# A change to a kernel

A Trainium2 kernel in raw Bass. Each change is traced through the code before it is run; then its result is given, and at the end why.

## The inputs

The reference program's inputs, by name, type and shape:

~~~text
L0_attn_x: float32 [4, 1024, 128]
L0_attn_w_q: float32 [128, 128]
L0_attn_w_k: float32 [128, 128]
L0_attn_w_v: float32 [128, 128]
L0_attn_w_o: float32 [128, 128]
L0_ffn_Wqkv: float32 [6, 128, 3072]
L0_ffn_q_scale: float32 [6, 64]
L0_ffn_k_scale: float32 [6, 64]
L0_ffn_Wo: float32 [6, 1024, 128]
L0_ffn_ln_g: float32 [6, 128]
L0_ffn_ln_b: float32 [6, 128]
L0_ffn_W1: float32 [6, 128, 682]
L0_ffn_b1: float32 [6, 682]
L0_ffn_W2: float32 [6, 341, 128]
L0_ffn_b2: float32 [6, 128]
~~~

## The kernel

This version passes the check below. Parts that the changes do not touch are left out, as marked.

~~~python
import numpy as np
import concourse.bass as bass
from concourse import mybir
from contextlib import ExitStack
F32 = mybir.dt.float32
BF16 = mybir.dt.bfloat16
ACT = mybir.ActivationFunctionType
ALU = mybir.AluOpType
AX = mybir.AxisListType
B, S, D = 4, 1024, 128
P = 128
T = S // P
CH = 512
C = S // CH
HA, DA = 16, 8
SCALE_A = 1.0 / float(np.sqrt(DA))
TERMS_Q = [0, 0, 1, 1, 0, 2]
TERMS_K = [0, 1, 0, 1, 2, 0]
HALF_TAKEN = (1, 4, 6)
SHIFT_ROW = 96
EPS = 1e-5
L, HB, DB, WIN = 6, 16, 64, 32
NP = HB // 2
SPAN = P + WIN
# ... lines 25 to 32 left out
def branch_a(nc, x, wA, cA, ident_d, causal_d, o_scr, xnt_scr, part_scr, m_scr):
    with ExitStack() as ctx:
        sb = lambda n, s, d=F32: ctx.enter_context(nc.sbuf_tensor(n, s, d))
        ps = lambda n: ctx.enter_context(nc.psum_tensor(n, [P, S], F32))
        sem = lambda n: ctx.enter_context(nc.semaphore(n))
        ident = sb("a_ident", [P, P])
        w = sb("a_w", [P, 5 * D])
        causal = sb("a_causal", [P, P])
        rope = sb("a_rope", [P, 2, S])
        xtok = sb("a_xtok", [P, T, D])
        xc = sb("a_xc", [P, T, D])
        sq = sb("a_sq", [P, T, D])
        mean, var, rstd = sb("a_mean", [P, T]), sb("a_var", [P, T]), sb("a_rstd", [P, T])
        std = sb("a_std", [P, T])
        xn = sb("a_xn", [P, T, D])
        xnt = sb("a_xnt", [P, S])
        cosq = sb("a_cosq", [P, 2, S])
        sinq = sb("a_sinq", [P, 2, S])
        rest = sb("a_rest", [P, 2, S])
        parts = sb("a_parts", [P, 2, 3, S], BF16)
        v = sb("a_v", [P, T, D])
        qs = sb("a_qstack", [P, HA * S], BF16)
        ks = sb("a_kstack", [P, HA * S], BF16)
        negm = sb("a_negm", [P, HA * T])
# ... lines 57 to 63 stand in the diff
        rec = sb("a_rec", [64, 2, CH])
        oh = sb("a_oh", [64, 2, CH])
        banks = [ps(f"a_ps{i}") for i in range(4)]
        const_in, w_in = sem("a_const_in"), sem("a_w_in")
        x_in, xnt_saved = sem("a_x_in"), sem("a_xnt_saved")
        zeroed = sem("a_zeroed")
        ln = sem("a_ln")
        std_done = sem("a_std_done")
        transposed, xnt_ready = sem("a_transposed"), sem("a_xnt_ready")
        proj, rot = sem("a_proj"), sem("a_rot")
        v_proj, v_ready = sem("a_v_proj"), sem("a_v_ready")
        rotated = sem("a_rotated")
        split = sem("a_split")
        parts_out, stacks_in = sem("a_parts_out"), sem("a_stacks_in")
        guard, guard_max = sem("a_guard"), sem("a_guard_max")
        low_ready, larger_ready, halved = sem("a_low_ready"), sem("a_larger_ready"), sem("a_halved")
        m_trans, m_ready = sem("a_m_trans"), sem("a_m_ready")
        m_out, m_in = sem("a_m_out"), sem("a_m_in")
        scored, exped, masked, summed = sem("a_scored"), sem("a_exped"), sem("a_masked"), sem("a_summed")
        vh_ready, recd = sem("a_vh_ready"), sem("a_recd")
        normed = [sem("a_normed0"), sem("a_normed1")]
        o_saved = [sem("a_o_saved0"), sem("a_o_saved1")]
        block = ctx.enter_context(nc.Block())
        NDMA_STACK = 16 * 2 * len(TERMS_Q)
        @block.sync
        def _(sp):
            for started in (xnt_saved, parts_out, m_out, o_saved[0], o_saved[1],):
                sp.nop().then_inc(started, 1)
            sp.dma_start(ident[:, :], ident_d).then_inc(const_in, 16)
            sp.dma_start(causal[:, :], causal_d).then_inc(const_in, 16)
            sp.dma_start(rope[:, :, :], cA).then_inc(const_in, 16)
            sp.dma_start(w[:, :], wA).then_inc(w_in, 16)
            with sp.Fori(0, B) as b:
                sp.wait_ge(ln, 1 + 7 * b)
                sp.dma_start(xtok[:, :, :], x[b].rearrange("(t p) d -> p t d", p=P)).then_inc(x_in, 16)
                sp.wait_ge(xnt_ready, b + 1)
                sp.dma_start(xnt_scr[b], xnt[:, :]).then_inc(xnt_saved, 16)
                for side in range(2):
                    sp.wait_ge(split, 6 * b + 5 + side)
                    sp.dma_start(part_scr[side].rearrange("t p n -> p t n"), parts[:, side, :, :]).then_inc(parts_out, 16)
                sp.wait_ge(parts_out, 1 + 32 * b + 32)
                sp.wait_ge(zeroed, 5)
                for stack, side, terms in ((qs, 0, TERMS_Q), (ks, 1, TERMS_K)):
                    for t, part in enumerate(terms):
                        sp.dma_start(stack[DA * t:DA * t + DA, :].rearrange("r (h n) -> r h n", h=HA),
                                     part_scr[side, part].rearrange("(h r) n -> r h n", r=DA)).then_inc(stacks_in, 16)
                sp.wait_ge(m_ready, b + 1)
                sp.dma_start(m_scr, negmt[:, :]).then_inc(m_out, 16)
                sp.wait_ge(m_out, 1 + 16 * b + 16)
# ... lines 113 to 157 stand in the diff
                dve.nop().then_inc(started, 1)
            dve.nop().then_inc(larger_ready, 4)
            with dve.Fori(0, B) as b:
                dve.wait_ge(x_in, 16 * b + 16)
                dve.wait_ge(transposed, 1 + b)
                n = 7 * b
                bc = lambda t: t[:, :].rearrange("p (t o) -> p t o", o=1).broadcast_to([P, T, D])
                nc.vector.tensor_reduce(mean[:, :], xtok[:, :, :], axis=AX.X, op=ALU.add).then_inc(ln, 1)
                dve.wait_ge(ln, 1 + n + 1)
                nc.vector.tensor_scalar(mean[:, :], mean[:, :], 1.0 / D, None, ALU.mult).then_inc(ln, 1)
                dve.wait_ge(ln, 1 + n + 2)
                nc.vector.tensor_tensor(xc[:, :, :], xtok[:, :, :], bc(mean), ALU.subtract).then_inc(ln, 1)
                dve.wait_ge(ln, 1 + n + 3)
                nc.vector.tensor_tensor(sq[:, :, :], xc[:, :, :], xc[:, :, :], ALU.mult).then_inc(ln, 1)
                dve.wait_ge(ln, 1 + n + 4)
                nc.vector.tensor_reduce(var[:, :], sq[:, :, :], axis=AX.X, op=ALU.add).then_inc(ln, 1)
                dve.wait_ge(ln, 1 + n + 5)
                nc.vector.tensor_scalar(var[:, :], var[:, :], 1.0 / D, EPS, ALU.mult, ALU.add).then_inc(ln, 1)
                dve.wait_ge(std_done, b + 1)
                nc.vector.reciprocal(rstd[:, :], std[:, :]).then_inc(ln, 1)
                dve.wait_ge(ln, 1 + n + 7)
                nc.vector.tensor_tensor(xn[:, :, :], xc[:, :, :], bc(rstd), ALU.mult).then_inc(recd, 1)
                dve.wait_ge(transposed, 1 + b + 1)
                dve.wait_ge(xnt_saved, 1 + 16 * b)
                nc.vector.tensor_copy(xnt[:, :], banks[0][:, :]).then_inc(xnt_ready, 1)
                dve.wait_ge(const_in, 48)
                for side in range(2):
                    for k, dst in ((0, cosq), (1, sinq)):
                        n4 = 2 * side + k
                        dve.wait_ge(proj, 8 * b + 2 * n4 + 2)
                        nc.vector.tensor_tensor(dst[:, side, :], banks[(n4 + 1) % 4][:, :], rope[:, k, :],
# ... lines 189 to 211 stand in the diff
                with dve.Fori(0, HA // 2) as hh:
# ... lines 213 to 219 stand in the diff
                        dve.wait_ge(o_saved[par], 1 + 32 * g)
                        nc.vector.tensor_tensor(oh[:, par, :], acc[0:64, 0:CH], rec[:, par, :], ALU.mult).then_inc(normed[par], 1)
        @block.scalar
        def _(act):
            with act.Fori(0, B) as b:
                act.wait_ge(ln, 1 + 7 * b + 6)
                nc.scalar.activation(std[:, :], var[:, :], ACT.Sqrt).then_inc(std_done, 1)
                nc.scalar.preload_act_table_set("exp_and_others")
                for part in range(3):
                    for side in range(2):
                        if part == 0:
                            act.wait_ge(parts_out, 1 + 32 * b)
                        act.wait_ge(rotated, 6 * b + 2 * part + side + 1)
                        nc.scalar.activation(parts[:, side, part, :], rest[:, side, :], ACT.Copy).then_inc(split, 1)
                act.wait_ge(v_proj, b + 1)
                nc.scalar.activation(v[:, :, :], banks[0][:, :].rearrange("p (t d) -> p t d", t=T), ACT.Copy).then_inc(v_ready, 1)
                with act.Fori(0, HA) as h:
                    g = b * HA + h
                    for qt in range(T):
                        act.wait_ge(guard, 8 * g + qt + 1)
                        act.wait_ge(larger_ready, 8 * g + qt + 1)
                        c0 = CH if qt in HALF_TAKEN else 0
                        nc.scalar.activation(low[:, qt % 4, c0:S], banks[qt % 4][:, c0:S], ACT.Copy).then_inc(low_ready, 1)
                with act.Fori(0, HA) as h:
# ... lines 244 to 256 stand in the diff
                pe.wait_ge(recd, b * (HA + 1) + 1)
                for t in range(T):
                    last = nc.tensor.transpose(banks[0][:, t * P:(t + 1) * P], xn[:, t, :], ident[:, :])
                last.then_inc(transposed, 1)
                pe.wait_ge(xnt_ready, b + 1)
                for n in range(4):
                    for c in range(C):
                        nc.tensor.matmul(banks[(n + 1) % 4][:, c * CH:(c + 1) * CH], w[:, n * D:(n + 1) * D],
                                         xnt[:, c * CH:(c + 1) * CH], start=True, stop=True).then_inc(proj, 1)
                pe.wait_ge(rot, 4 * b + 4)
                for t in range(T):
                    last = nc.tensor.matmul(banks[0][:, t * P:(t + 1) * P], xnt[:, t * P:(t + 1) * P],
                                            w[:, 4 * D:5 * D], start=True, stop=True)
                last.then_inc(v_proj, 1)
                with pe.Fori(0, HA) as h:
                    g = b * HA + h
                    pe.wait_ge(zeroed, 5)
                    pe.wait_ge(v_ready, b + 1)
                    pe.wait_ge(stacks_in, NDMA_STACK * (b + 1))
                    for qt in range(T):
                        pe.wait_ge(larger_ready, 8 * g + qt + 1)
                        for c in range(C):
                            last = nc.tensor.matmul(banks[qt % 4][:, c * CH:(c + 1) * CH],
# ... lines 280 to 327 stand in the diff
        ps = lambda n: ctx.enter_context(nc.psum_tensor(n, [P, S], F32))
        sem = lambda n: ctx.enter_context(nc.semaphore(n))
        base = sb("base", [P, 4, S])
        table = sb("table", [P, 4, S])
        consts = sb("consts", [P, CONSTS])
        ident, mean_w = (consts[:, i * P:(i + 1) * P] for i in range(2))
        headsum = consts[:, 2 * P:2 * P + 32]
        cmask = consts[:, 2 * P + 32:2 * P + 32 + 3 * SPAN].rearrange("p (m n) -> p m n", m=3)
        mask = sb("mask", [P, 3, 2, SPAN], BF16)
        identb = sb("identb", [P, P], BF16)
        onesb = sb("onesb", [P, P], BF16)
        zerob = sb("zerob", [P, P], BF16)
        wo_a = sb("wo_a", [P, D])
        wqk, wv, wo = sb("wqk", [P, 2 * P]), sb("wv", [P, P]), sb("wo", [P, D])
        w1, w2 = sb("w1", [P, 2 * DIP]), sb("w2", [P, NJ, D])
        scales, par = sb("scales", [P, 4]), sb("par", [P, 9])
        xa, xb = sb("xa", [P, S + 1]), sb("xb", [P, S + 1])
# ... lines 345 to 348 left out
        qp = sb("qp", [P, 2, S + WIN])
        kk = sb("kk", [P, S])
        qpb = sb("qpb", [P, 2, S + WIN], BF16)
        kb = sb("kb", [P, WIN + S], BF16)
        negm = sb("negm", [P, T, 2])
        dm = sb("dm", [P, 2, S + WIN], BF16)
        va = sb("va", [P, T, 2, P])
        vnext = sb("vnext", [P, T, P])
        prob = sb("prob", [P, T, 2, SPAN])
        rec, lnden, ot = sb("rec", [P, 2, CH]), sb("lnden", [P, 2, CH]), sb("ot", [P, S])
        xcen, xsq, lnvar, rstd, xm, xnn = (t[:, 0:C, :].rearrange("p c n -> p (c n)")
                                           for t in (rcos, sq, raw, swp, rsin, rsum))
        hid = raw_swp[:, 0:NJ * C, :].rearrange("p (j c) n -> p j (c n)", j=NJ)
        gate = sb("gate", [P, 2, CH])
        xtok, oa, yout = sb("xtok", [P, T, D]), sb("oa", [P, S]), sb("yout", [P, T, D])
        epsc = sb("epsc", [P, 2])
        pq, pS, po, py = (ps(n) for n in ("pq", "pS", "po", "py"))
        bank = lambda t, i: t[:, i * CH:(i + 1) * CH]
        const_in, base_in, woa_in = sem("const_in"), sem("base_in"), sem("woa_in")
# ... lines 368 to 373 left out
        raw_ready, swapped, rotated = sem("raw_ready"), sem("swapped"), sem("rotated")
# ... lines 375 to 382 left out
        scored, exped, valued = sem("scored"), sem("exped"), sem("valued")
# ... lines 384 to 389 left out
        block = ctx.enter_context(nc.Block())
        proj_bank = lambda n: bank((pq, po)[n // 2], n % 2)
        QK_BLOCKS = [(0, 0, 64), (1, 64, 128)]
        def units(eng, first, second, middle, last, before, after, batch_start, batch_end):
            with eng.Fori(0, B) as b:
                batch_start(b)
                with eng.Fori(0, L) as l:
# ... lines 397 to 400 left out
                    with eng.Fori(2, NP) as i:
                        middle(f * NP + i)
                    last(f, f * NP + NP, l)
                    after(b, l, f)
                batch_end(b)
        @block.sync
        def _(sp):
            for started in (out_saved, swapped, rinv_in):
                sp.nop().then_inc(started, 1)
            sp.dma_start(consts[:, :], cM).then_inc(const_in, 16)
# ... lines 411 to 413 left out
            def load_qk(pair):
                sp.dma_start(wqk[:, :], w_pair[pair, :, 0:2 * P]).then_inc(wqk_in, 16)
            def load_v(pair):
                sp.dma_start(wv[:, :], w_pair[pair, :, 2 * P:3 * P]).then_inc(wv_in, 16)
            def load_wo(v, pair):
                sp.wait_ge(wo_done, 1 + v)
                sp.dma_start(wo[:, :], w_oB[pair]).then_inc(wo_in, 16)
# ... lines 421 to 431 left out
            with sp.Fori(0, B) as b:
                sp.wait_ge(fin, 1 + b)
                for lo, hi, off in ((0, 64, 0), (64, 128, 1)):
                    sp.dma_start(xa[lo:hi, off:off + S], xnt_scr[b, lo:hi, :]).then_inc(xs_in, 16)
                sp.dma_start(oa[:, :], o_scr[b]).then_inc(oa_in, 16)
                sp.wait_ge(fin_sum, 1 + b)
                sp.dma_start(xtok[:, :, :], x[b].rearrange("(t p) d -> p t d", p=P)).then_inc(xtok_in, 16)
                with sp.Fori(0, L) as l:
# ... lines 440 to 451 left out
                    sp.dma_start(par[:, :], par_d[l, :, 4:13]).then_inc(ffw_in, 16)
                    sp.dma_start(w1[:, :], w_1[l]).then_inc(ffw_in, 16)
                    sp.dma_start(w2[:, :, :], w_2[l].rearrange("(j p) d -> p j d", p=P)).then_inc(ffw_in, 16)
                    with sp.Fori(1, NP - 1) as i:
# ... lines 456 to 467 left out
            sp.wait_ge(out_saved, 1 + 16 * B)
        @block.gpsimd
        def _(pool):
            for started in (rot_sum, v_placed):
                pool.nop().then_inc(started, 1)
# ... lines 473 to 481 left out
            def add_rotated(u):
                for j in range(4):
                    pool.wait_ge(rotated, 1 + 8 * u + 4 + j + 1)
                    if j == 0:
                        pool.wait_ge(qk_ready, 1 + 6 * u)
                    nc.gpsimd.tensor_tensor(rsum[:, j, :], rcos[:, j, :], rsin[:, j, :], ALU.add).then_inc(rot_sum, 1)
            def diagonals(v):
                for part in range(2):
                    tiles = slice(part * T // 2, (part + 1) * T // 2)
# ... lines 491 to 493 left out
                    for h in range(2):
                        nc.gpsimd.tensor_tensor(dm[:, h, part * CH:(part + 1) * CH].rearrange("p (t n) -> p t n", n=P),
                                                identb[:, :].rearrange("p (o n) -> p o n", o=1).broadcast_to([P, T // 2, P]),
                                                negm[:, tiles, h:h + 1].broadcast_to([P, T // 2, P]),
                                                ALU.mult).then_inc(diag_ready, 1)
            def place_v(u):
                pool.wait_ge(act_read, 1 + ACT_ITEMS * u + ACT_ITEMS)
                for h in range(2):
                    if h == 0:
                        pool.wait_ge(valued, 1 + 2 * u)
                    ins = nc.gpsimd.tensor_tensor(va[:, :, h, h * DB:(h + 1) * DB], vnext[:, :, h * DB:(h + 1) * DB],
                                                  onesb[:, 0:DB].rearrange("p (o n) -> p o n", o=1).broadcast_to([P, T, DB]),
                                                  ALU.mult)
# ... lines 507 to 516 left out
        @block.vector
        def _(dve):
            for started in (fin_sum, xa_ready, dve_read, o_ready, qk_ready, rotated):
                dve.nop().then_inc(started, 1)
            dve.wait_ge(const_in, 16)
# ... lines 522 to 526 left out
            def rotate(u, which, start=None):
# ... lines 528 to 530 left out
                for j in range(4):
# ... lines 532 to 535 left out
                    elif j == 0:
                        dve.wait_ge(swapped, 1 + 64 * u + 64)
                    k, c = j % 2, j // 2
                    nc.vector.tensor_tensor(dst[:, j, :], src[:, j, :], table[:, 2 * k + which, c * CH:(c + 1) * CH],
                                            ALU.mult).then_inc(rotated, 1)
            def maxima(v):
                for qt in range(T):
                    dve.wait_ge(guard, T * v + qt + 1)
                    nc.vector.tensor_reduce(negm[:, qt, :], bank(pS, qt % 2)[:, 0:2 * SPAN].rearrange("p (h n) -> p h n", h=2),
                                            axis=AX.X, op=ALU.max, negate=True).then_inc(negm_ready, 1)
            def divide(v, half):
                src = (pq, po)[half]
                cols = slice(half * CH, (half + 1) * CH)
                dve.wait_ge(rec_ready, 2 * v + half + 1)
                nc.vector.tensor_tensor(ot[0:64, cols], src[0:64, 0:CH], rec[0:64, half, :], ALU.mult)
                nc.vector.tensor_tensor(ot[64:128, cols], src[64:128, CH:2 * CH], rec[64:128, half, :],
                                        ALU.mult).then_inc(o_ready, 1)
            def normalise(u, items):
                for j in items:
                    c = j // 2
                    if j == 1:
                        dve.wait_ge(rinv_in, 1 + 16 * BCAST * (u + 1))
                        dve.wait_ge(rot_sum, 1 + 4 * u + 4)
                        dve.wait_ge(scored, 1 + T * u)
                    if j % 2 == 0:
                        for h, lo, hi in QK_BLOCKS:
                            nc.vector.tensor_tensor(qp[lo:hi, h, c * CH:(c + 1) * CH], rsum[lo:hi, j, :],
                                                    rinv[lo:hi, j, :], ALU.mult).then_inc(qk_ready, 1)
                    else:
                        nc.vector.tensor_tensor(kk[:, c * CH:(c + 1) * CH], rsum[:, j, :], rinv[:, j, :],
                                                ALU.mult).then_inc(qk_ready, 1)
# ... lines 567 to 583 left out
            def last(f, u, l):
# ... lines 585 to 587 left out
            def after(b, l, f):
                dve.wait_ge(wo_done, 1 + NP * f + NP)
                for c in range(C):
                    for lo, hi, off in ((0, 64, 0), (64, 128, 1)):
                        cols = slice(c * CH + off, (c + 1) * CH + off)
                        ins = nc.vector.tensor_tensor(xb[lo:hi, cols], py[lo:hi, c * CH:(c + 1) * CH], xa[lo:hi, cols], ALU.add)
                ins.then_inc(xb_ready, 1)
                dve.wait_ge(xb_ready, f + 1)
                for c in range(C):
                    dve.wait_ge(f_mean, C * f + c + 1)
                    nc.vector.tensor_tensor(xcen[:, c * CH:(c + 1) * CH], xb[:, c * CH:(c + 1) * CH], bank(pq, c),
                                            ALU.subtract).then_inc(f_cen, 1)
                for c in range(C):
                    dve.wait_ge(f_rstd, C * f + c + 1)
                    if c == 0:
                        dve.wait_ge(f_cen, C * f + C)
                    nc.vector.tensor_tensor(xm[:, c * CH:(c + 1) * CH], xcen[:, c * CH:(c + 1) * CH],
                                            rstd[:, c * CH:(c + 1) * CH], ALU.mult).then_inc(f_xm, 1)
                for n in range(C * NJ):
                    c, j = n // NJ, n % NJ
                    dve.wait_ge(f_gate, C * NJ * f + n + 1)
                    nc.vector.scalar_tensor_tensor(hid[:, j, c * CH:(c + 1) * CH], (pq, pS)[n % 2][:, 0:CH],
                                                   par[:, 2 + j:3 + j], gate[:, n % 2, :], ALU.add, ALU.mult).then_inc(f_hid, 1)
                dve.wait_ge(f_down, C * f + C)
                for c in range(C):
                    for lo, hi, off in ((0, 64, 0), (64, 128, 1)):
                        cols = slice(c * CH + off, (c + 1) * CH + off)
                        ins = nc.vector.scalar_tensor_tensor(xa[lo:hi, cols], py[lo:hi, c * CH:(c + 1) * CH],
                                                             par[lo:hi, 8:9], xb[lo:hi, cols], ALU.add, ALU.add)
                ins.then_inc(xa_ready, 1)
            def batch_end(b):
                dve.wait_ge(xa_ready, 1 + L * b + L)
                for lo, hi, off in ((0, 64, 0), (64, 128, 1)):
                    ins = nc.vector.tensor_copy(ot[lo:hi, :], xa[lo:hi, off:off + S])
# ... lines 622 to 625 left out
                nc.vector.tensor_tensor(yout[:, :, :], pq[:, :].rearrange("p (t d) -> p t d", t=T), xtok[:, :, :],
                                        ALU.add).then_inc(fin_sum, 1)
            units(dve, first, middle, middle, last, lambda b, l, f: None, after, lambda b: None, batch_end)
        @block.scalar
        def _(act):
            for started in (table_ready, act_read,):
                act.nop().then_inc(started, 1)
            act.wait_ge(pool_init, 1)
            def take_qk(u):
                for j in range(4):
                    act.wait_ge(filled, 1 + ITEMS * u + j + 1)
                    if j == 0:
                        act.wait_ge(swapped, 1 + 64 * u)
                        act.wait_ge(rotated, 1 + 8 * u)
                    nc.scalar.activation(raw[:, j, :], proj_bank(j), ACT.Copy).then_inc(raw_ready, 1)
                    nc.scalar.activation(sq[:, j, :], proj_bank(j), ACT.Square).then_inc(act_read, 1)
            def round_qk(u):
                act.wait_ge(qk_ready, 1 + 6 * u + 2)
                nc.scalar.activation(kb[:, WIN:WIN + S], kk[:, :], ACT.Copy).then_inc(bf_ready, 1)
                for c in range(C):
# ... lines 646 to 649 left out
            def exps(v, kts):
                for kt in kts:
                    act.wait_ge(scored, 1 + T * v + kt + 1)
                    nc.scalar.activation(prob[:, kt, :, :], bank(pS, kt % 2)[:, 0:2 * SPAN].rearrange("p (h n) -> p h n", h=2),
                                         ACT.Exp).then_inc(exped, 1)
# ... lines 655 to 687 left out
            def last(f, u, l):
# ... lines 689 to 693 left out
            def after(b, l, f):
                for c in range(C):
                    act.wait_ge(f_cen, C * f + c + 1)
                    nc.scalar.activation(xsq[:, c * CH:(c + 1) * CH], xcen[:, c * CH:(c + 1) * CH], ACT.Square).then_inc(f_sq, 1)
                for c in range(C):
                    act.wait_ge(f_var, C * f + c + 1)
                    nc.scalar.activation(lnvar[:, c * CH:(c + 1) * CH], bank(pS, c), ACT.Ln, bias=epsc[:, 0:1]).then_inc(f_ln, 1)
                for c in range(C):
                    act.wait_ge(f_ln, C * f + c + 1)
                    nc.scalar.activation(rstd[:, c * CH:(c + 1) * CH], lnvar[:, c * CH:(c + 1) * CH], ACT.Exp,
                                         scale=-0.5).then_inc(f_rstd, 1)
                for c in range(C):
                    act.wait_ge(f_xm, C * f + c + 1)
                    if c == 0:
                        act.wait_ge(ffw_in, 48 * f + 48)
                    nc.scalar.activation(xnn[:, c * CH:(c + 1) * CH], xm[:, c * CH:(c + 1) * CH], ACT.Identity,
                                         scale=par[:, 0:1], bias=par[:, 1:2]).then_inc(f_xn, 1)
                for n in range(C * NJ):
                    j = n % NJ
                    act.wait_ge(f_up, C * NJ * f + n + 1)
                    nc.scalar.activation(gate[:, n % 2, :], (pq, pS)[n % 2][:, CH:2 * CH], ACT.Gelu,
                                         bias=par[:, 5 + j:6 + j]).then_inc(f_gate, 1)
            def before(b, l, f):
                nc.scalar.preload_act_table_set(EXP_LN_SET)
            def next_table(f):
                act.wait_ge(base_in, 16)
                act.wait_ge(scales_in, 16 * f + 16)
                act.wait_ge(rotated, 1 + 8 * NP * f)
# ... lines 722 to 724 left out
            units(act, first, middle, middle, last, before, after, lambda b: None, lambda b: None)
        @block.tensor
        def _(pe):
            for started in (fin, filled, wo_done, scored, valued):
                pe.nop().then_inc(started, 1)
            pe.wait_ge(pool_init, 1)
            pe.wait_ge(dve_init, 1)
            pe.wait_ge(const_in, 16)
# ... lines 733 to 739 left out
            def norms(u):
                pe.wait_ge(act_read, 1 + ACT_ITEMS * u + 4)
                for j in range(4):
                    last = nc.tensor.matmul(po[32 * j:32 * j + 32, 0:CH], headsum, sq[:, j, :], start=True, stop=True,
                                            skip_group_check=True)
                last.then_inc(filled, 1)
            def project_v(u):
                pe.wait_ge(wv_in, 16 * u + 16)
                for n in range(2):
                    for t in range(4):
                        tt = 4 * n + t
                        last = nc.tensor.matmul(bank(pq, n)[:, t * P:(t + 1) * P], xa[:, tt * P:(tt + 1) * P], wv[:, :],
                                                start=True, stop=True)
                    last.then_inc(filled, 1)
            def maxima(v):
                for qt in range(T):
                    if qt % 4 == 0:
                        pe.wait_ge(bf_ready, 3 * v + 2 + qt // 4)
                    if qt >= 2:
                        pe.wait_ge(negm_ready, T * v + qt - 1)
                    dst = bank(pS, qt % 2)
# ... lines 761 to 765 left out
            def attend(v, pq_free, po_free):
                def score(kt):
                    if kt < 2:
                        pe.wait_ge(negm_ready, T * v + T - 1 + kt)
                    else:
                        pe.wait_ge(exped, T * v + kt - 1)
                    dst = bank(pS, kt % 2)[:, 0:2 * SPAN]
                    nc.tensor.matmul(dst, kk[:, kt * P:(kt + 1) * P], qp[:, :, kt * P:kt * P + SPAN],
                                     start=True, stop=False)
                    nc.tensor.matmul(dst, identb[:, :], mask[:, 0, :, :], start=False, stop=False)
                    if kt in (0, 3):
                        pe.wait_ge(diag_ready, 4 * v + (2 if kt == 0 else 4))
                    nc.tensor.matmul(dst, onesb[:, :], dm[:, :, kt * P:kt * P + SPAN], start=False,
                                     stop=True).then_inc(scored, 1)
                def values(kt):
                    pe.wait_ge(exped, T * v + kt + 1)
                    if kt == 0:
                        pe.wait_ge(v_placed, 1 + v + 1)
                        pq_free()
                    if kt == 3:
                        po_free()
                    for half, dst in ((0, pq), (1, po)):
                        lo, hi = max(kt * P, half * CH), min(kt * P + SPAN, (half + 1) * CH)
                        if lo >= hi:
                            continue
                        for h in range(2):
                            last = nc.tensor.matmul(bank(dst, h)[:, lo - half * CH:hi - half * CH], va[:, kt, h, :],
                                                    prob[:, kt, h, lo - kt * P:hi - kt * P],
                                                    start=(kt == (0, 3)[half]), stop=False, skip_group_check=True)
                        if (half, kt) in ((0, 3), (1, 7)):
                            last.then_inc(valued, 1)
# ... lines 797 to 801 left out
            def project_out(v):
                pe.wait_ge(o_ready, 1 + 2 * v + 2)
                pe.wait_ge(wo_in, 16 * v + 16)
                for c in range(C):
                    last = nc.tensor.matmul(bank(py, c), wo[:, :], ot[:, c * CH:(c + 1) * CH], start=False, stop=False,
                                            skip_group_check=True)
# ... lines 808 to 810 left out
            def before(b, l, f):
# ... lines 812 to 814 left out
                for c in range(C):
                    nc.tensor.matmul(bank(py, c)[:, 0:2 * SPAN], zerob[:, :], mask[:, 0, :, :], start=True, stop=False,
                                     skip_group_check=True)
# ... lines 818 to 836 left out
            def rest(u):
# ... lines 838 to 842 left out
            def last(f, u, l):
# ... lines 844 to 847 left out
            def after(b, l, f):
# ... lines 849 to 856 left out
                for n in range(C * NJ):
# ... lines 858 to 860 left out
                    for k in range(2):
                        last = nc.tensor.matmul((pq, pS)[n % 2][:, k * CH:(k + 1) * CH],
# ... lines 863 to 865 left out
                for c in range(C):
                    pe.wait_ge(f_hid, C * NJ * f + (c + 1) * NJ)
                    for j in range(NJ):
                        last = nc.tensor.matmul(bank(py, c), w2[:, j, :], hid[:, j, c * CH:(c + 1) * CH],
                                                start=(j == 0), stop=(j == NJ - 1))
                    last.then_inc(f_down, 1)
            def batch_end(b):
                pe.wait_ge(straight, b + 1)
                pe.wait_ge(oa_in, 16 * b + 16)
                for t in range(T):
                    dst = pq[:, t * P:(t + 1) * P]
                    nc.tensor.matmul(dst, oa[:, t * P:(t + 1) * P], wo_a[:, :], start=(t % 4 == 0), stop=False,
                                     skip_group_check=True)
                    last = nc.tensor.matmul(dst, ot[:, t * P:(t + 1) * P], ident, start=False, stop=False,
                                            skip_group_check=True)
                last.then_inc(fin, 1)
            units(pe, first, second, middle, last, before, after, batch_start, batch_end)
def build(nc, a, out):
    o_scr = nc.dram_tensor("o_scr", (B, D, S), F32).ap()
# ... lines 885 to 891 left out
def position_constants():
# ... lines 893 to 916 left out
    pair = (np.arange(P)[:, None] // DB == np.arange(32)[None, :] // 16).astype(f)
# ... lines 918 to 920 left out
def lay_out(i):
# ... lines 922 to 926 left out
    rot = np.concatenate([np.arange(DB // 2, DB), np.arange(DB // 2)])
# ... lines 928 to 934 left out
    qs, ks = np.asarray(i["L0_ffn_q_scale"]), np.asarray(i["L0_ffn_k_scale"])
# ... lines 936 to 938 left out
    par = c(np.concatenate([two(qs), two(qs[:, rot]), two(ks), two(ks[:, rot]),
                            np.asarray(i["L0_ffn_ln_g"])[:, :, None], np.asarray(i["L0_ffn_ln_b"])[:, :, None],
                            cols(b1[:, :DI]), cols(b1[:, DI:]), np.asarray(i["L0_ffn_b2"])[:, :, None]], 2))
    par = c(np.concatenate([par, par[:1]], 0))
# ... lines 943 to 956 left out
~~~

## The check

Each version is built for the chip and then run in the instruction-level simulator with its race detector on. The run must end, and the outputs must be finite and agree with the reference within bounds. A version can fail by a data race, a semaphore race, a deadlock, NaN or inf, wrong values, a read of memory that it has not written, or a refusal by the build. The simulator fills memory that was never written with NaN and refuses most reads of bytes that still belong to an earlier tile.

## Change 1, to the kernel above

~~~diff
--- before.py
+++ after.py
@@ -57,7 +57,7 @@
         low = sb("a_low", [P, 4, S], BF16)
         larger, half2, half3 = (sb(n, [P, T, w], BF16) for n, w in (("a_larger", CH), ("a_half2", CH // 2), ("a_half3", CH // 4)))
         negmt = sb("a_negmt", [P, P], BF16)
-        vh = sb("a_vh", [P, T, 32])
+        vh = sb("a_vh", [P, 2, T, 32])
         ones = sb("a_ones", [P, 32])
         prob = sb("a_prob", [P, 4, S])
         diag = sb("a_diag", [P, 2, P])
@@ -113,45 +113,45 @@
                 sp.dma_start(qs[SHIFT_ROW:SHIFT_ROW + 1, :], m_scr.rearrange("(a m) n -> a (m n)", a=1)).then_inc(m_in, 16)
                 with sp.Fori(0, HA // 2) as hh:
                     for par in range(2):
-                        g = b * (HA // 2) + hh
-                        sp.wait_ge(normed[par], 1 + g + 1)
-                        for c in range(C):
-                            sp.dma_start(o_scr[b, bass.ds((2 * hh + par) * DA, DA), c * CH:(c + 1) * CH],
-                                         oh[32 * c:32 * c + DA, par, :]).then_inc(o_saved[par], 16)
-            sp.wait_ge(xnt_saved, 1 + 16 * B)
-            for par in range(2):
-                sp.wait_ge(o_saved[par], 1 + 32 * B * HA // 2)
-        @block.gpsimd
-        def _(pool):
-            nc.gpsimd.memset(qs[:, :], 0.0).then_inc(zeroed, 1)
-            nc.gpsimd.memset(ks[:, :], 0.0).then_inc(zeroed, 1)
-            nc.gpsimd.memset(vh[:, :, :], 0.0).then_inc(zeroed, 1)
-            nc.gpsimd.memset(ones[:, :], 1.0).then_inc(zeroed, 1)
-            pool.wait_ge(zeroed, 4)
-            pool.wait_ge(const_in, 48)
-            nc.gpsimd.memset(ks[SHIFT_ROW:SHIFT_ROW + 1, :], 1.0).then_inc(zeroed, 1)
-            pool.wait_ge(zeroed, 5)
-            with pool.Fori(0, B) as b:
-                for side in range(2):
-                    pool.wait_ge(rot, 4 * b + 2 * side + 2)
-                    nc.gpsimd.tensor_tensor(rest[:, side, :], cosq[:, side, :], sinq[:, side, :], ALU.add).then_inc(rotated, 1)
-                for step in range(2):
+                            g = b * (HA // 2) + hh
+                            sp.wait_ge(normed[par], 1 + g + 1)
+                            for c in range(C):
+                                sp.dma_start(o_scr[b, bass.ds((2 * hh + par) * DA, DA), c * CH:(c + 1) * CH],
+                                             oh[32 * c:32 * c + DA, par, :]).then_inc(o_saved[par], 16)
+                sp.wait_ge(xnt_saved, 1 + 16 * B)
+                for par in range(2):
+                    sp.wait_ge(o_saved[par], 1 + 32 * B * HA // 2)
+            @block.gpsimd
+            def _(pool):
+                nc.gpsimd.memset(qs[:, :], 0.0).then_inc(zeroed, 1)
+                nc.gpsimd.memset(ks[:, :], 0.0).then_inc(zeroed, 1)
+                nc.gpsimd.memset(vh[:, :, :, :], 0.0).then_inc(zeroed, 1)
+                nc.gpsimd.memset(ones[:, :], 1.0).then_inc(zeroed, 1)
+                pool.wait_ge(zeroed, 4)
+                pool.wait_ge(const_in, 48)
+                nc.gpsimd.memset(ks[SHIFT_ROW:SHIFT_ROW + 1, :], 1.0).then_inc(zeroed, 1)
+                pool.wait_ge(zeroed, 5)
+                with pool.Fori(0, B) as b:
                     for side in range(2):
-                        pool.wait_ge(split, 6 * b + 2 * step + side + 1)
-                        pool.wait_ge(rotated, 6 * b + 2 * step + side + 1)
-                        nc.gpsimd.tensor_tensor(rest[:, side, :], rest[:, side, :], parts[:, side, step, :],
-                                                ALU.subtract).then_inc(rotated, 1)
-                with pool.Fori(0, HA) as h:
-                    g = b * HA + h
-                    pool.wait_ge(v_ready, b + 1)
-                    pool.wait_ge(summed, 1 + 8 * g)
-                    nc.gpsimd.tensor_copy(vh[:, :, 0:DA], v[:, :, bass.ds(h * DA, DA)]).then_inc(vh_ready, 1)
-                    for kt in range(T):
-                        pool.wait_ge(exped, 8 * g + kt + 1)
-                        if kt >= 2:
-                            pool.wait_ge(summed, 1 + 8 * g + kt - 1)
-                        nc.gpsimd.tensor_tensor(diag[:, kt % 2, :], prob[:, kt % 4, kt * P:(kt + 1) * P], causal[:, :],
-                                                ALU.mult).then_inc(masked, 1)
+                        pool.wait_ge(rot, 4 * b + 2 * side + 2)
+                        nc.gpsimd.tensor_tensor(rest[:, side, :], cosq[:, side, :], sinq[:, side, :], ALU.add).then_inc(rotated, 1)
+                    for step in range(2):
+                        for side in range(2):
+                            pool.wait_ge(split, 6 * b + 2 * step + side + 1)
+                            pool.wait_ge(rotated, 6 * b + 2 * step + side + 1)
+                            nc.gpsimd.tensor_tensor(rest[:, side, :], rest[:, side, :], parts[:, side, step, :],
+                                                    ALU.subtract).then_inc(rotated, 1)
+                    with pool.Fori(0, HA // 2) as hh:
+                      for par in range(2):
+                        h = 2 * hh + par
+                        g = b * HA + h
+                        pool.wait_ge(v_ready, b + 1)
+                        nc.gpsimd.tensor_copy(vh[:, par, :, 0:DA], v[:, :, bass.ds(h * DA, DA)]).then_inc(vh_ready, 1)
+                        for kt in range(T):
+                            pool.wait_ge(exped, 8 * g + kt + 1)
+                            pool.wait_ge(summed, 8 * g + kt + 3)
+                            nc.gpsimd.tensor_tensor(diag[:, kt % 2, :], prob[:, kt % 4, kt * P:(kt + 1) * P], causal[:, :],
+                                                    ALU.mult).then_inc(masked, 1)
         @block.vector
         def _(dve):
             for started in (ln, guard_max, halved, normed[0], normed[1]):
@@ -189,23 +189,26 @@
                                                 ALU.mult).then_inc(rot, 1)
                 with dve.Fori(0, HA) as h:
                     g = b * HA + h
-                    for qt in range(T):
-                        dve.wait_ge(low_ready, 8 * g + qt + 1)
-                        if qt == 0:
-                            dve.wait_ge(halved, 1 + 2 * g)
-                        head = banks[qt % 4][:, 0:CH] if qt in HALF_TAKEN else low[:, qt % 4, 0:CH]
-                        nc.vector.tensor_tensor(larger[:, qt, :], head, low[:, qt % 4, CH:2 * CH],
-                                                ALU.max).then_inc(larger_ready, 1)
-                    dve.wait_ge(larger_ready, 4 + 8 * g + 8)
-                    nc.vector.tensor_tensor(half2[:, :, :], larger[:, :, 0:CH // 2], larger[:, :, CH // 2:CH],
-                                            ALU.max).then_inc(halved, 1)
-                    dve.wait_ge(halved, 1 + 2 * g + 1)
-                    dve.wait_ge(guard_max, 1 + g)
-                    nc.vector.tensor_tensor(half3[:, :, :], half2[:, :, 0:CH // 4], half2[:, :, CH // 4:CH // 2],
-                                            ALU.max).then_inc(halved, 1)
-                    dve.wait_ge(halved, 1 + 2 * g + 2)
-                    nc.vector.tensor_reduce(negm[:, bass.ds(h * T, T)], half3[:, :, :], axis=AX.X,
-                                            op=ALU.max, negate=True).then_inc(guard_max, 1)
+                    for group in range(2):
+                        n = 2 * g + group
+                        tiles = slice(4 * group, 4 * group + 4)
+                        for qt in range(4 * group, 4 * group + 4):
+                            dve.wait_ge(low_ready, 8 * g + qt + 1)
+                            if qt == 4 * group:
+                                dve.wait_ge(halved, 1 + 2 * n)
+                            head = banks[qt % 4][:, 0:CH] if qt in HALF_TAKEN else low[:, qt % 4, 0:CH]
+                            nc.vector.tensor_tensor(larger[:, qt, :], head, low[:, qt % 4, CH:2 * CH],
+                                                    ALU.max).then_inc(larger_ready, 1)
+                        dve.wait_ge(larger_ready, 4 + 4 * n + 4)
+                        nc.vector.tensor_tensor(half2[:, tiles, :], larger[:, tiles, 0:CH // 2], larger[:, tiles, CH // 2:CH],
+                                                ALU.max).then_inc(halved, 1)
+                        dve.wait_ge(halved, 1 + 2 * n + 1)
+                        dve.wait_ge(guard_max, 1 + n)
+                        nc.vector.tensor_tensor(half3[:, tiles, :], half2[:, tiles, 0:CH // 4],
+                                                half2[:, tiles, CH // 4:CH // 2], ALU.max).then_inc(halved, 1)
+                        dve.wait_ge(halved, 1 + 2 * n + 2)
+                        nc.vector.tensor_reduce(negm[:, bass.ds(h * T + 4 * group, 4)], half3[:, tiles, :], axis=AX.X,
+                                                op=ALU.max, negate=True).then_inc(guard_max, 1)
                 dve.wait_ge(m_trans, b + 1)
                 dve.wait_ge(m_out, 1 + 16 * b)
                 nc.vector.tensor_copy(negmt[:, :], banks[0][:, 0:P]).then_inc(m_ready, 1)
@@ -213,7 +216,7 @@
                     g = b * (HA // 2) + hh
                     for par in range(2):
                         acc = banks[2 + par]
-                        dve.wait_ge(summed, 1 + 8 * (2 * g + par) + 8)
+                        dve.wait_ge(summed, 4 + 8 * (2 * g + par) + 8)
                         dve.wait_ge(normed[par], 1 + g)
                         nc.vector.reciprocal(rec[:, par, :], acc[64:128, 0:CH]).then_inc(recd, 1)
                         dve.wait_ge(recd, b + 2 * g + par + 2)
@@ -244,13 +247,12 @@
                     g = b * HA + h
                     for kt in range(T):
                         act.wait_ge(scored, 8 * g + kt + 1)
-                        if kt >= 4:
-                            act.wait_ge(summed, 1 + 8 * g + kt - 3)
+                        act.wait_ge(summed, 8 * g + kt + 1)
                         nc.scalar.activation(prob[:, kt % 4, :], banks[kt % 2][:, :], ACT.Exp, scale=SCALE_A).then_inc(exped, 1)
         @block.tensor
         def _(pe):
-            for started in (transposed, summed,):
-                pe.nop().then_inc(started, 1)
+            pe.nop().then_inc(transposed, 1)
+            pe.nop().then_inc(summed, 4)
             pe.wait_ge(const_in, 48)
             pe.wait_ge(w_in, 16)
             with pe.Fori(0, B) as b:
@@ -280,48 +282,53 @@
                                                     qs[0:SHIFT_ROW, bass.ds(h * S + qt * P, P)],
                                                     ks[0:SHIFT_ROW, bass.ds(h * S + c * CH, CH)], start=True, stop=True)
                         last.then_inc(guard, 1)
-                pe.wait_ge(guard_max, 1 + HA * (b + 1))
+                pe.wait_ge(guard_max, 1 + 2 * HA * (b + 1))
                 nc.tensor.transpose(banks[0][:, 0:P], negm[:, :], ident[:, :]).then_inc(m_trans, 1)
-                with pe.Fori(0, HA // 2) as hh:
+                def score(h, kt):
+                    g = b * HA + h
+                    if kt >= 2:
+                        pe.wait_ge(exped, 8 * g + kt - 1)
+                    for c in range(C):
+                        last = nc.tensor.matmul(banks[kt % 2][:, c * CH:(c + 1) * CH], ks[:, bass.ds(h * S + kt * P, P)],
+                                                qs[:, bass.ds(h * S + c * CH, CH)], start=True, stop=True)
+                    last.then_inc(scored, 1)
+                def values(h, par, hh, kt):
+                    g = b * HA + h
+                    acc = banks[2 + par]
+                    pe.wait_ge(masked, 8 * g + kt + 1)
+                    if kt == 0:
+                        pe.wait_ge(vh_ready, g + 1)
+                        pe.wait_ge(normed[par], 1 + b * (HA // 2) + hh)
+                    for c in range(C):
+                        rows = acc[32 * c:32 * c + 32, :]
+                        dc = kt - c * (CH // P)
+                        if 0 <= dc < CH // P:
+                            nc.tensor.matmul(rows[:, dc * P:(dc + 1) * P], vh[:, par, kt, :], diag[:, kt % 2, :],
+                                             start=(kt == 0), stop=False, skip_group_check=True)
+                        q0 = max(0, (dc + 1) * P)
+                        if q0 < CH:
+                            nc.tensor.matmul(rows[:, q0:CH], vh[:, par, kt, :], prob[:, kt % 4, c * CH + q0:(c + 1) * CH],
+                                             start=(kt == 0 and c > 0), stop=False, skip_group_check=True)
+                    for c in range(C):
+                        last = nc.tensor.matmul(acc[64 + 32 * c:96 + 32 * c, 0:CH], ones[:, :],
+                                                prob[:, kt % 4, c * CH:(c + 1) * CH],
+                                                start=(kt == 0), stop=(kt == T - 1), skip_group_check=True)
+                    last.then_inc(summed, 1)
+                def pair(hh, last):
                     for par in range(2):
                         h = 2 * hh + par
-                        g = b * HA + h
-                        acc = banks[2 + par]
-                        def score(kt):
-                            if kt >= 2:
-                                pe.wait_ge(exped, 8 * g + kt - 1)
-                            elif kt == 0:
-                                pe.wait_ge(m_in, 16 * b + 16)
-                            for c in range(C):
-                                last = nc.tensor.matmul(banks[kt % 2][:, c * CH:(c + 1) * CH],
-                                                        ks[:, bass.ds(h * S + kt * P, P)],
-                                                        qs[:, bass.ds(h * S + c * CH, CH)], start=True, stop=True)
-                            last.then_inc(scored, 1)
-                        def values(kt):
-                            pe.wait_ge(masked, 8 * g + kt + 1)
-                            if kt == 0:
-                                pe.wait_ge(vh_ready, g + 1)
-                                pe.wait_ge(normed[par], 1 + b * (HA // 2) + hh)
-                            for c in range(C):
-                                rows = acc[32 * c:32 * c + 32, :]
-                                dc = kt - c * (CH // P)
-                                if 0 <= dc < CH // P:
-                                    nc.tensor.matmul(rows[:, dc * P:(dc + 1) * P], vh[:, kt, :], diag[:, kt % 2, :],
-                                                     start=(kt == 0), stop=False, skip_group_check=True)
-                                q0 = max(0, (dc + 1) * P)
-                                if q0 < CH:
-                                    nc.tensor.matmul(rows[:, q0:CH], vh[:, kt, :], prob[:, kt % 4, c * CH + q0:(c + 1) * CH],
-                                                     start=(kt == 0 and c > 0), stop=False, skip_group_check=True)
-                            for c in range(C):
-                                last = nc.tensor.matmul(acc[64 + 32 * c:96 + 32 * c, 0:CH], ones[:, :],
-                                                        prob[:, kt % 4, c * CH:(c + 1) * CH],
-                                                        start=(kt == 0), stop=(kt == T - 1), skip_group_check=True)
-                            last.then_inc(summed, 1)
-                        score(0)
                         for kt in range(T):
                             if kt + 1 < T:
-                                score(kt + 1)
-                            values(kt)
+                                score(h, kt + 1)
+                            elif not (last and par == 1):
+                                pe.wait_ge(exped, 8 * (b * HA + h) + T - 1)
+                                score(h + 1, 0)
+                            values(h, par, hh, kt)
+                pe.wait_ge(m_in, 16 * b + 16)
+                score(0, 0)
+                with pe.Fori(0, HA // 2 - 1) as hh:
+                    pair(hh, False)
+                pair(HA // 2 - 1, True)
 def branch_b(nc, x, w_pair, w_oB, w_1, w_2, par_d, cB, cM, w_oA, xnt_scr, o_scr, rinv_scr, out):
     with ExitStack() as ctx:
         sb = lambda n, s, d=F32: ctx.enter_context(nc.sbuf_tensor(n, s, d))
~~~

### Trace

1. Hunks in the diff's order.
- `vh` grows from `[P, T, 32]` to `[P, 2, T, 32]`, 1 KiB more per partition.
- In the sync block, the store body under `for par` moves from column 24 to 28. `sp.wait_ge(xnt_saved, 1 + 16 * B)` and the `o_saved` loop move from column 12 to 16. `@block.gpsimd` and `def _(pool)` move from 8 to 12.
- Pool: loops over `hh` and `par`, writes `vh[:, par]`, drops the per-head `summed` wait, and waits `summed` at `8 * g + kt + 3`.
- Vector, guard: two groups of four tiles, touching `larger`, `half2`, `half3`, `negm`, `halved` and `guard_max`.
- Vector, divide: `summed` offset 1 becomes 4.
- Scalar: an unconditional wait on `summed` at `8 * g + kt + 1`.
- Tensor: `summed` starts at 4, `guard_max` is awaited at `1 + 2 * HA * (b + 1)`, and score(h+1, 0) is issued before values(h, 7). The last pair is peeled.

2. Does the `vh` double buffer hold? The copy for head g overwrites what values of head g-2 read. Pool has already passed `summed >= 8(g-1) + 7 + 3` for head g-1. Less the initial 4, that is 8(g-1)+6 finished values, so every one of head g-2 (the first 8(g-1)) is complete. The memset `vh[:, :, :, :]` precedes `pool.wait_ge(zeroed, 5)`, so columns 8 to 31 are zero in both halves. For g=0 and g=1, no earlier reader exists. The removed wait is covered.

3. The `diag` slots. Values (g, kt) read `diag[kt % 2]`, so the write at kt needs 8g+kt-1 values finished. The wait 8g+kt+3 minus 4 is 8g+kt-1. At g=0, kt=0 the wait is 3, met by the initial 4. At g=1, kt=0 it is 11, meaning 7 finished: head 0's kt=6, the last user of slot 0. At g=1, kt=7 it is 18, meaning 14 finished, which is kt=5 of head 1, slot 1. Closed.

4. The `prob` slots. ACT writes `prob[kt % 4]` and needs 8g+kt-3 values finished; 8g+kt+1 minus 4 is exactly that. For g=1, kt=0 it is 5: head 0's kt=0 to 4, the last being slot 0's user. At g=0, kt=3 the wait is 4, met at the start. Pool's read of the same slot comes before the matmul through `pe.wait_ge(masked, 8 * g + kt + 1)`. Closed.

5. Score banks across heads. Score(h+1, 0) writes bank 0, last read by exp kt=6; the explicit `exped` wait is `8g + T - 1` = 8g+7, which is that exp. Score(h+1, 1) writes bank 1, last read by exp kt=7, with no wait in `score`. Before it PE passes values(h, 7), whose `masked >= 8g + 8` was raised after Pool's `exped >= 8g + 8`. Closed. Could the early score cause a cycle? Exp kt=7 needs score 7, already issued, and 8g+4 values finished, also issued earlier, so score(h+1, 0)'s wait on kt=6 is reachable.

6. The peeled pair. In a batch, `Fori(0, 7)` covers h = 0 to 13, whose last `score(h + 1, 0)` is head 14; `pair(7, True)` scores 15 and stops there. That gives 8 scores for each of 16 heads. `score(0, 0)` follows `m_in`. Bank 0's guard transpose was copied before `m_ready`, hence before `m_in`. Closed.

7. Guard groups. With n = 2g + group, `larger_ready` must reach 4+4n+4: n=0 gives 8, the initial 4 plus tiles 0 to 3; n=1 gives 12; g=15, group 1 (n=31) gives 132 = 4+128. `halved` starts at 1 and gains 2 per group, matching `1 + 2 * n`, +1 and +2. `guard_max` gains one per group, 32 per batch, and PE waits 33 for b=0. `negm` columns h*8+4*group, 4 wide, cover all 128. ACT's wait of 8g+qt+1 on `larger_ready` still counts tiles. Closed.

8. Divide. `summed >= 4 + 8(2g+par) + 8` for the first head is 12: initial 4 plus 8 values. The accumulator bank is not reused by values of head h+2 until `normed[par]`. Closed.

9. The sync re-indentation. Is the tail still after the batch loop? `with sp.Fori(0, B) as b:` stands at column 12 with its body at 16, and `with sp.Fori(0, HA // 2) as hh:` is at 16. The moved `sp.wait_ge(xnt_saved, 1 + 16 * B)` is at 16 too, so it closes the `hh` loop but is inside the batch loop. With B = 4 it requires 65. In trip b=0, `xnt_saved` has received one nop increment and one `sp.dma_start(xnt_scr[b], ...)` of 16: 17. Can any other increment arrive? Every other save comes in trips b=1 to 3 of this same SP queue, behind the wait.

10. The second wait is alike: `1 + 32 * B * HA // 2` = 1025, while after b=0 `o_saved[par]` holds 1 + 8*2*16 = 257. SP stays at the `xnt_saved` wait at the end of the first batch. DVE at b=1 waits for `x_in >= 32`, which only SP's next load can supply; PE then waits for `recd`, and ACT for `ln`. Pool waits for `rot` at 6.

11. The gpsimd definition. At column 12 it lies in the body of the sync function, after the batch loop. Whether the builder accepts an engine body declared inside another's is not shown. If it emits the pool stream as usual, step 9 applies; if the stream were absent, `zeroed` would never reach 5, and SP would stall even earlier. A refusal is possible but rests on unseen behaviour. The body under `for par` at column 28 is uniform and legal Python.

12. Ranking. The attention rework closes throughout: `summed`, `vh`, `diag`, `prob` and the score banks are all ordered. The certain fault is the final waits drawn into the batch loop, asking 65 when 17 is the most that can come; it stalls SP in trip 0 on every schedule. A builder refusal over the nested block is the lesser alternative. The forecast is a hang.

Verdict before the run: it deadlocks (chance of passing: 4 in 100).

### Result

The version deadlocked.

~~~text
DeadlockException: Deadlock detected!
simulate(): machine quiescent with 24 timeline(s) still parked — deadlock:
  core 0 I-165: parked on SemWait { wait: SyncWait { sync_type: semaphore, id: 103, ant_name: Some("a_xnt_saved"), wait_mode: sem_ge_imm, wait_value: Some(65), wait_reg: None }, receive_overhead_ns: 0 }
  core 0 I-188: parked on SemWait { wait: SyncWait { sync_type: semaphore, id: 110, ant_name: Some("a_rot"), wait_mode: sem_ge_reg, wait_value: None, wait_reg: Some("Pool_tmp_185") }, receive_overhead_ns: 35 }
  core 0 I-363: parked on SemWait { wait: SyncWait { sync_type: semaphore, id: 102, ant_name: Some("a_x_in"), wait_mode: sem_ge_reg, wait_value: None, wait_reg: Some("DVE_tmp_359") }, receive_overhead_ns: 11 }
  core 0 I-583: parked on SemWait { wait: SyncWait { sync_type: semaphore, id: 105, ant_name: Some("a_ln"), wait_mode: sem_ge_reg, wait_value: None, wait_reg: Some("Activation_tmp_580") }, receive_overhead_ns: 8 }
  core 0 I-745: parked on SemWait { wait: SyncWait { sync_type: semaphore, id: 131, ant_name: Some("a_recd"), wait_mode: sem_ge_reg, wait_value: None, wait_reg: Some("PE_tmp_742") }, receive_overhead_ns: 29 }
[cut]
~~~

## Trying a fix

Step 9 found it: I-165 is parked on `a_xnt_saved` for 65, while 17 have arrived. Steps 10 and 11 cover the other printed waits and the nesting. The repair moves the tail outside the batch loop and `@block.gpsimd` outside the sync function. The message is cut.

~~~diff
--- before.py
+++ after.py
@@ -119,29 +119,29 @@
                                 sp.dma_start(o_scr[b, bass.ds((2 * hh + par) * DA, DA), c * CH:(c + 1) * CH],
                                              oh[32 * c:32 * c + DA, par, :]).then_inc(o_saved[par], 16)
-                sp.wait_ge(xnt_saved, 1 + 16 * B)
-                for par in range(2):
-                    sp.wait_ge(o_saved[par], 1 + 32 * B * HA // 2)
-            @block.gpsimd
-            def _(pool):
-                nc.gpsimd.memset(qs[:, :], 0.0).then_inc(zeroed, 1)
-                nc.gpsimd.memset(ks[:, :], 0.0).then_inc(zeroed, 1)
-                nc.gpsimd.memset(vh[:, :, :, :], 0.0).then_inc(zeroed, 1)
-                nc.gpsimd.memset(ones[:, :], 1.0).then_inc(zeroed, 1)
-                pool.wait_ge(zeroed, 4)
-                pool.wait_ge(const_in, 48)
-                nc.gpsimd.memset(ks[SHIFT_ROW:SHIFT_ROW + 1, :], 1.0).then_inc(zeroed, 1)
-                pool.wait_ge(zeroed, 5)
-                with pool.Fori(0, B) as b:
+            sp.wait_ge(xnt_saved, 1 + 16 * B)
+            for par in range(2):
+                sp.wait_ge(o_saved[par], 1 + 32 * B * HA // 2)
+        @block.gpsimd
+        def _(pool):
+            nc.gpsimd.memset(qs[:, :], 0.0).then_inc(zeroed, 1)
+            nc.gpsimd.memset(ks[:, :], 0.0).then_inc(zeroed, 1)
+            nc.gpsimd.memset(vh[:, :, :, :], 0.0).then_inc(zeroed, 1)
+            nc.gpsimd.memset(ones[:, :], 1.0).then_inc(zeroed, 1)
+            pool.wait_ge(zeroed, 4)
+            pool.wait_ge(const_in, 48)
+            nc.gpsimd.memset(ks[SHIFT_ROW:SHIFT_ROW + 1, :], 1.0).then_inc(zeroed, 1)
+            pool.wait_ge(zeroed, 5)
+            with pool.Fori(0, B) as b:
+                for side in range(2):
+                    pool.wait_ge(rot, 4 * b + 2 * side + 2)
+                    nc.gpsimd.tensor_tensor(rest[:, side, :], cosq[:, side, :], sinq[:, side, :], ALU.add).then_inc(rotated, 1)
+                for step in range(2):
                     for side in range(2):
-                        pool.wait_ge(rot, 4 * b + 2 * side + 2)
-                        nc.gpsimd.tensor_tensor(rest[:, side, :], cosq[:, side, :], sinq[:, side, :], ALU.add).then_inc(rotated, 1)
-                    for step in range(2):
-                        for side in range(2):
-                            pool.wait_ge(split, 6 * b + 2 * step + side + 1)
-                            pool.wait_ge(rotated, 6 * b + 2 * step + side + 1)
-                            nc.gpsimd.tensor_tensor(rest[:, side, :], rest[:, side, :], parts[:, side, step, :],
-                                                    ALU.subtract).then_inc(rotated, 1)
-                    with pool.Fori(0, HA // 2) as hh:
-                      for par in range(2):
+                        pool.wait_ge(split, 6 * b + 2 * step + side + 1)
+                        pool.wait_ge(rotated, 6 * b + 2 * step + side + 1)
+                        nc.gpsimd.tensor_tensor(rest[:, side, :], rest[:, side, :], parts[:, side, step, :],
+                                                ALU.subtract).then_inc(rotated, 1)
+                with pool.Fori(0, HA // 2) as hh:
+                    for par in range(2):
                         h = 2 * hh + par
                         g = b * HA + h
~~~

After four trips `xnt_saved` holds 1 + 16 * 4 = 65 and each `o_saved[par]` 1025, so the final waits are met once the batch loop ends. No count, tile or order within the streams changes. The remaining risk is a fault in the attention rework that only batches 1 to 3 or the race detector would show; the recounted `summed`, `vh`, `diag`, `prob` and bank waits hold across batches, so a pass is likely. Chance of passing: 90 in 100.

The patched version passed the check.

The run confirms the cure: the batch loop ends and the attention rework passes with it; the patched version was not run on a chip. The forecast's "No count, tile or order within the streams changes" misses one thing: SP's final waits now run once after the loop, not in every trip. The patch gives up nothing of the rework and adds no order. Whether moving `@block.gpsimd` was needed was not tested alone.

## Why change 1 failed

The deciding rule is from the code: a wait inside a loop may ask only for increments that can arrive without its own engine getting past that wait. Before the change, the column of the final waits, that of the batch loop's `with`, kept them outside the loop. By the code's arithmetic a chip would hang too (not run); the Trainium skill's page "Debugging Trainium Hangs" names an unsatisfiable set of semaphore waits as a usual cause.

The trace in hindsight. The forecast of a hang was right. Step 9 decided it, and step 10 named the waits at which the other engines stopped.

Step 11 left open whether a gpsimd body declared inside the sync body is built. The result settles this: the program was built, and a Pool instruction is parked on `a_rot`, so the stream existed and had passed its waits on `zeroed`. That doubt rested on unseen builder behaviour.

The attention code of steps 2 to 8 stands unchanged in the patched version, which passed.

To carry over. When a diff re-indents lines around a loop, compare the column of each trailing wait with the column of the loop's `with`. For a wait that lands inside, count what its semaphore can hold when a trip, the first one included, reaches it.
